# Layer-normalised causal rotary attention with a sigmoid gate and residual

A Trainium2 kernel in raw Bass, and a series of changes to it. Each change is traced through the code, then its result is given.

`plan()` sorts the work of four batches into one list of steps, and each engine walks that list in the same order and acts on the steps that are its own. TensorE makes projections, scores for the maxima, transposed scores, value sums and transposes in eight PSUM banks: three for maxima, two for exponentials, one for `o_ps` and two shared "work" banks taken in turn. VectorE and ScalarE empty the banks, GpSimd does elementwise SBUF work, and queries and keys are split into three bf16 parts that DMAs stack into `qk`. Order between engines comes from semaphores alone: `done_pe` and `taken` count finished and emptied steps per kind, and `count()` gives the value to wait for. The buffer `probs` first serves as the staging area `stage` for raw weights and factors.

## The inputs

The reference program's inputs, by name, type and shape:

~~~text
L0_attn_x: float32 [4, 512, 256]
L0_attn_Wqkv: float32 [768, 256]
L0_attn_bqkv: float32 [768]
L0_attn_Wo: float32 [256, 256]
L0_attn_bo: float32 [256]
L0_ffn_factors: float32 [8, 256, 256]
L0_ffn_bias: float32 [256]
~~~

## The kernel

This version passes the check below.

~~~python
from contextlib import ExitStack
import numpy as np
import concourse.bass as bass
from concourse import mybir
ALU = mybir.AluOpType
ACT = mybir.ActivationFunctionType
AX_X = mybir.AxisListType.X
F32 = mybir.dt.float32
F32R = mybir.dt.float32r
BF16 = mybir.dt.bfloat16
P = 128
B, T, C = 4, 512, 256
H, HD = 16, 16
HALF = HD // 2
RANK = 8
QT = T // P
KC = C // P
Q_PARTS = (0, 0, 1, 1, 0, 2)
K_PARTS = (0, 1, 0, 1, 2, 0)
DOT_ROWS = len(Q_PARTS) * HD
SHIFT_ROWS = 2
ROWS = DOT_ROWS + SHIFT_ROWS
GROUPS = H // 4
PAIRS = H // 2
UNITS = 2
UH = H // UNITS
UR = P // UNITS
UP = PAIRS // UNITS
UG = GROUPS // UNITS
PARITIES = 2
STACK_DMAS = 2 * 2 * len(Q_PARTS)
EPS = 1e-5
MASKED = -1e30
TWO_ONES = float(np.array([0x3F803F80], np.uint32).view(np.float32)[0])
SPLIT_PRODUCTS = ((0, 0), (0, 1), (1, 0))
SCORE_BANKS = 3
EXP_BANKS = 2
WORK_BANKS = 2
X_SLOTS = 3
PROB_SLOTS = 3
MAX_CHUNKS = 11
LEAD = 0.5
EXP_CHUNKS = 5
def max_chunk(group, c):
    h = 4 * group
    if c < 4:
        return 3, [h + c]
    if c < 8:
        return 2, [h + c - 4]
    if c < 10:
        return 1, [h + 2 * (c - 8), h + 2 * (c - 8) + 1]
    return 0, [h, h + 1, h + 2, h + 3]
def exp_chunk(pair, c):
    h = 2 * pair
    if c < 2:
        return [(h + c, 0, 0)]
    if c < 4:
        return [(h + c - 2, 1, 0), (h + c - 2, 3, 3 * P)]
    return [(h, 2, 0), (h + 1, 2, 2 * P)]
def prob_place(head, key_tile):
    for c in range(EXP_CHUNKS):
        for h, j, col in exp_chunk(head // 2, c):
            if (h, j) == (head, key_tile):
                return c, col
def timed(steps, start, end):
    return [(start + (end - start) * n / len(steps), step) for n, step in enumerate(steps)]
def attention_steps(b, u):
    s = []
    for pair in range(u * UP, (u + 1) * UP):
        before = (b * PAIRS + pair) // 2 - 1
        gb, g = before // GROUPS, before % GROUPS
        for c in range(EXP_CHUNKS):
            s.append(("scores", b, pair * EXP_CHUNKS + c))
            if pair % 2 == 0 and before >= 0:
                s += {1: [("values", gb, g)], 3: [("take_o", gb, g)]}.get(c, [])
            if pair % 2 == 1 and before >= 0 and c == 0:
                s.append(("turn_o", gb, g))
    return s
def plan():
    steps = []
    for b in range(B):
        at = float(UNITS * b)
        start, span = {0: (-3.2, 0.3), 1: (-1.3, 0.9), 3: (at - 2.8, 0.8)}.get(b, (at - 3.0, 0.8))
        for share, kind, i in (
                (-0.5, "stats", 0), (-0.4, "rstd", 0), (-0.1, "normalise", 0), (0.0, "turn_x", 0), (0.05, "turn_x", 1),
                (0.15, "project_qk", 0), (0.25, "project_qk", 1), (0.3, "rotate", 0), (0.45, "high", 0),
                (0.5, "rest", 0), (0.5, "project_qk", 2), (0.6, "project_qk", 3), (0.65, "middle", 0),
                (0.7, "low", 0), (0.75, "rotate", 1), (0.9, "high", 1), (0.95, "rest", 1),
                (1.1, "middle", 1), (1.15, "low", 1)):
            steps.append((start + span * share, (kind, b, i)))
        steps.append((start - 0.8 * span if b >= X_SLOTS else -9.0, ("load", b, 0)))
        steps += [(start + 1.2 * span, ("stack", b, u)) for u in range(UNITS)]
        start, span = (at - 1.35, 0.45) if b else (-2.0, 0.15)
        steps += timed([("project_vg", b, t) for t in range(QT)] + [("gate_tanh", b, 0), ("gate", b, 0)],
                       start, start + span)
        for u in range(UNITS):
            unit = at + u
            n = UG * MAX_CHUNKS
            steps += timed([("maxima", b, i) for i in range(u * n, (u + 1) * n)], unit - 1.0 - LEAD, unit - LEAD)
            steps.append((unit - LEAD + 0.02, ("shift", b, u)))
            steps += timed(attention_steps(b, u), unit, unit + 1)
        start = at + UNITS + 0.4
        steps += timed([("turn_y", b, 0), ("turn_y", b, 1), ("project_o", b, 0), ("project_o", b, 1)],
                       start, start + 0.2)
    end = UNITS * B
    g = GROUPS - 1
    steps += timed([("values", B - 1, g), ("take_o", B - 1, g), ("turn_o", B - 1, g)], end, end + 0.1)
    return [step for _, step in sorted(steps, key=lambda s: s[0])]
WORK_KINDS = ("turn_x", "project_qk", "project_vg", "shift", "turn_o", "turn_y", "project_o")
def block_kernel(nc, x, wqk, bqk, wv, wo, factors, bias_rows, cos, sin, out):
    steps = plan()
    seen, nth, work_order = {}, {}, []
    for step in steps:
        seen[step[0]] = seen.get(step[0], 0) + 1
        nth[step] = seen[step[0]]
        if step[0] in WORK_KINDS:
            work_order.append(step)
    work_use = {step: n for n, step in enumerate(work_order)}
    def count(kind, b, i=0):
        return nth[(kind, b, i)]
    with ExitStack() as ctx:
        def sb(name, shape, dt=F32):
            return ctx.enter_context(nc.sbuf_tensor(name, shape, dt))
        def bank(name):
            return ctx.enter_context(nc.psum_tensor(name, [P, 512], F32))
        def sem(name):
            return ctx.enter_context(nc.semaphore(name))
        ident = sb("ident", [P, P])
        ident_bf = sb("ident_bf", [P, P], BF16)
        later_k = sb("later_k", [P, P], BF16)
        later_q = sb("later_q", [P, P], BF16)
        cos_t = sb("cos_t", [P, T])
        sin_t = sb("sin_t", [P, T])
        wqk_sb = sb("wqk_sb", [P, 2, KC, 4 * P], F32R)
        bqk_sb = sb("bqk_sb", [P, 4])
        wvg_sb = sb("wvg_sb", [P, 2, KC, 2 * C], F32R)
        wo_sb = sb("wo_sb", [P, 2, KC, C], F32R)
        bias_sb = sb("bias_sb", [P, 3 * C])
        xbuf = sb("xbuf", [P, X_SLOTS, QT, C])
        stats = sb("stats", [P, QT, 6])
        moments = sb("moments", [P, QT, 2])
        rstd = sb("rstd", [P, QT])
        minus_half = sb("minus_half", [P, QT])
        xn = sb("xn", [P, QT, C])
        gate_t = xn
        xnT = sb("xnT", [P, 2, KC, T], F32R)
        by_cos = sb("by_cos", [P, 2, T])
        by_sin = sb("by_sin", [P, 2, T])
        rotated = sb("rotated", [P, 2, T])
        parts = sb("parts", [P, 2, 3, 2, T], BF16)
        qk = [[sb(f"stack_{n}{i}", [P, H, T], BF16) for n in "qk"] for i in range(2)]
        vaug = sb("vaug", [P, 2, QT, H, HD + 1])
        gate = sb("gate", [P, 2, QT, C])
        rowmax = sb("rowmax", [P, QT, H])
        shift = sb("shift", [UH, SHIFT_ROWS, T], BF16)
        probs = sb("probs", [P, PROB_SLOTS, EXP_CHUNKS, T])
        oT = sb("oT", [P, T])
        rden = sb("rden", [P, QT, 4])
        y = sb("y", [P, QT, C])
        yT = sb("yT", [P, 2, KC, T], F32R)
        result = sb("result", [P, 2, 2, C])
        stage = probs[:, :, :, :].rearrange("p a c t -> p (a c t)")
        fac_end = KC * RANK * C
        fac = stage[:, 0:fac_end].rearrange("p (k r e) -> p k r e", k=KC, r=RANK)
        raw_qk = stage[:, fac_end:fac_end + KC * 4 * P].rearrange("p (k n) -> p k n", k=KC)
        raw_v, raw_o = (stage[:, a:a + KC * C].rearrange("p (k n) -> p k n", k=KC)
                        for a in (fac_end + KC * 4 * P, fac_end + KC * (4 * P + C)))
        score_ps = [bank(f"score_ps{i}") for i in range(SCORE_BANKS)]
        exp_ps = [bank(f"exp_ps{i}") for i in range(EXP_BANKS)]
        o_ps = bank("o_ps")
        work_ps = [bank(f"work_ps{i}") for i in range(WORK_BANKS)]
        s_weights = sem("weights_loaded")
        s_vweights = sem("vg_weights_loaded")
        s_x = [sem(f"x_loaded{i}") for i in range(X_SLOTS)]
        s_consts = sem("constants_built")
        s_pool_own = sem("pool_own")
        s_dve_own = sem("dve_own")
        s_ones = sem("value_ones_set")
        s_k_ones = sem("stack_ones_set")
        s_fac = sem("factors_loaded")
        s_bias = sem("bias_loaded")
        s_factors = sem("factors_summed")
        s_split_high = sem("weights_high")
        s_split = sem("weights_split")
        s_high_x = sem("xnT_high_ready")
        s_high_y = sem("yT_high_ready")
        done_pe = {k: sem(f"pe_{k}") for k in WORK_KINDS + ("maxima", "scores", "values")}
        taken = {k: sem(f"taken_{k}") for k in WORK_KINDS + ("maxima", "scores", "take_o")}
        s_moments = sem("moments_ready")
        s_rstd = sem("rstd_ready")
        s_xn = sem("xn_ready")
        s_rotated = sem("rotated_ready")
        s_high = sem("high_ready")
        s_rest = sem("rest_ready")
        s_middle = sem("middle_ready")
        s_low = sem("low_ready")
        s_stack = [[sem(f"stacked{i}_{u}") for u in range(UNITS)] for i in range(PARITIES)]
        s_shift = [[sem(f"shift_stacked{i}_{u}") for u in range(UNITS)] for i in range(PARITIES)]
        s_gate_t = sem("gate_tanh_ready")
        s_gate = sem("gate_ready")
        s_gated = sem("output_gated")
        s_result = sem("result_ready")
        s_out = [sem(f"out_stored{i}") for i in range(2)]
        x_v = x.rearrange("b (t p) c -> b p t c", p=P)
        out_v = out.rearrange("b (t p) c -> b p t c", p=P)
        def work(step):
            return work_ps[work_use[step] % WORK_BANKS]
        def wait_work_bank(pe, step):
            n = work_use[step] - WORK_BANKS
            if n >= 0:
                before = work_order[n]
                pe.wait_ge(taken[before[0]], nth[before])
        block = ctx.enter_context(nc.Block())
        @block.sync
        def _(sp):
            sp.dma_start(xbuf[:, 0], x_v[0]).then_inc(s_x[0], 16)
            sp.dma_start(raw_qk, wqk.rearrange("(k p) n -> p k n", p=P)).then_inc(s_weights, 16)
            sp.dma_start(bqk_sb[:], bqk).then_inc(s_weights, 16)
            sp.dma_start(cos_t[:], cos).then_inc(s_weights, 16)
            sp.dma_start(sin_t[:], sin).then_inc(s_weights, 16)
            sp.dma_start(raw_v, wv.rearrange("(k p) n -> p k n", p=P)).then_inc(s_vweights, 16)
            sp.dma_start(raw_o, wo.rearrange("(k p) n -> p k n", p=P)).then_inc(s_vweights, 16)
            for k in range(KC):
                sp.dma_start(fac[:, k], factors[:, k * P:(k + 1) * P, :].rearrange("r p e -> p r e")
                             ).then_inc(s_fac, 16)
            sp.dma_start(bias_sb[:], bias_rows).then_inc(s_bias, 16)
            for kind, b, i in steps:
                if kind == "load" and b > 0:
                    if b >= X_SLOTS:
                        sp.wait_ge(s_result, count("project_o", b - X_SLOTS, 1))
                    sp.dma_start(xbuf[:, b % X_SLOTS], x_v[b]).then_inc(s_x[b % X_SLOTS], 16)
                elif kind == "stack":
                    if b >= PARITIES:
                        sp.wait_ge(done_pe["scores"], count("scores", b - PARITIES, (i + 1) * UP * EXP_CHUNKS - 1))
                    for n, numbers in enumerate((Q_PARTS, K_PARTS)):
                        for part, (kept, signal) in enumerate((("high", s_high), ("middle", s_middle), ("low", s_low))):
                            sp.wait_ge(signal, count(kept, b, n))
                            for g in (g for g, number in enumerate(numbers) if number == part):
                                for half in range(2):
                                    row = g * HD + half * HALF
                                    sp.dma_start(qk[b % PARITIES][n][row:row + HALF, i * UH:(i + 1) * UH, :],
                                                 parts[i * UR:(i + 1) * UR, n, part, half, :]
                                                 ).then_inc(s_stack[b % PARITIES][i], 16)
                elif kind == "project_o":
                    n = count(kind, b, i)
                    sp.wait_ge(s_result, n)
                    sp.dma_start(out_v[b, :, 2 * i:2 * i + 2, :], result[:, i]).then_inc(s_out[i], 16)
            for i in range(2):
                sp.wait_ge(s_out[i], 16 * B)
        products = [(k, parts_of) for k in range(KC) for parts_of in SPLIT_PRODUCTS]
        @block.tensor
        def _(pe):
            for step in steps:
                kind, b, i = step
                if kind in WORK_KINDS:
                    wait_work_bank(pe, step)
                    ps = work(step)
                if kind == "turn_x":
                    if b == 0 and i == 0:
                        pe.wait_ge(s_consts, 4)
                    pe.wait_ge(s_xn, count("normalise", b))
                    for t in range(QT):
                        mm = pe.transpose(ps[:, t * P:(t + 1) * P], xn[:, t, i * P:(i + 1) * P], ident[:])
                    mm.then_inc(done_pe[kind], 1)
                elif kind == "project_qk":
                    if b == 0 and i == 0:
                        pe.wait_ge(s_split, 1)
                    pe.wait_ge(taken["turn_x"], count("turn_x", b, KC - 1))
                    for n, (k, (a, m)) in enumerate(products):
                        mm = pe.matmul(ps[:, :], wqk_sb[:, a, k, i * P:(i + 1) * P], xnT[:, m, k, :],
                                       start=(n == 0), stop=(n == len(products) - 1))
                    mm.then_inc(done_pe[kind], 1)
                elif kind == "project_vg":
                    if b == 0 and i == 0:
                        pe.wait_ge(s_split, 4)
                    for n, (k, (a, m)) in enumerate(products):
                        mm = pe.matmul(ps[:, :], xnT[:, a, k, i * P:(i + 1) * P], wvg_sb[:, m, k, :],
                                       start=(n == 0), stop=(n == len(products) - 1))
                    mm.then_inc(done_pe[kind], 1)
                elif kind == "maxima":
                    n = count(kind, b, i)
                    if n > SCORE_BANKS:
                        pe.wait_ge(taken[kind], n - SCORE_BANKS)
                    if i % (UG * MAX_CHUNKS) == 0:
                        unit = i // (UG * MAX_CHUNKS)
                        pe.wait_ge(s_stack[b % PARITIES][unit], 16 * STACK_DMAS * (b // PARITIES + 1))
                    sps = score_ps[(n - 1) % SCORE_BANKS]
                    tile, heads = max_chunk(i // MAX_CHUNKS, i % MAX_CHUNKS)
                    width = (tile + 1) * P
                    for s, h in enumerate(heads):
                        pe.matmul(sps[:, s * width:(s + 1) * width],
                                  qk[b % 2][0][0:DOT_ROWS, h, tile * P:(tile + 1) * P],
                                  qk[b % 2][1][0:DOT_ROWS, h, 0:width], start=(s == 0), stop=False)
                    diagonal = sps[:, 0:len(heads) * width].rearrange("p (h k) -> p h k", k=width)[:, :, tile * P:]
                    mm = pe.matmul(diagonal, ident_bf[:], later_k[:].unsqueeze(1).broadcast_to([P, len(heads), P]), start=False, stop=True)
                    mm.then_inc(done_pe[kind], 1)
                elif kind == "shift":
                    pe.wait_ge(taken["maxima"], count("maxima", b, (i + 1) * UG * MAX_CHUNKS - 1))
                    for t in range(QT):
                        mm = pe.transpose(ps[0:UH, t * P:(t + 1) * P], rowmax[:, t, i * UH:(i + 1) * UH], ident[:])
                    mm.then_inc(done_pe[kind], 1)
                elif kind == "scores":
                    n = count(kind, b, i)
                    if n > EXP_BANKS:
                        pe.wait_ge(taken[kind], n - EXP_BANKS)
                    if i % (UP * EXP_CHUNKS) == 0:
                        unit = i // (UP * EXP_CHUNKS)
                        pe.wait_ge(s_shift[b % PARITIES][unit], 16 * SHIFT_ROWS * (b // PARITIES + 1))
                        if b == 0 and unit == 0:
                            pe.wait_ge(s_k_ones, PARITIES)
                    eps = exp_ps[(n - 1) % EXP_BANKS]
                    blocks = exp_chunk(i // EXP_CHUNKS, i % EXP_CHUNKS)
                    for n, (h, j, col) in enumerate(blocks):
                        pe.matmul(eps[:, col:col + T - j * P],
                                  qk[b % 2][1][0:ROWS, h, j * P:(j + 1) * P],
                                  qk[b % 2][0][0:ROWS, h, j * P:T], start=(n == 0), stop=False)
                    if len(blocks) == 1:
                        diagonal = eps[:, 0:P]
                    else:
                        step_c = blocks[1][2] // P
                        diagonal = eps[:, :].rearrange("p (n q) -> p n q", q=P)[:, 0:step_c + 1:step_c, :]
                    mm = pe.matmul(diagonal, ident_bf[:], later_q[:].unsqueeze(1).broadcast_to([P, len(blocks), P]), start=False, stop=True)
                    mm.then_inc(done_pe[kind], 1)
                elif kind == "values":
                    pe.wait_ge(taken["scores"], (b * PAIRS + 2 * i + 2) * EXP_CHUNKS)
                    n = count(kind, b, i)
                    if n > 1:
                        pe.wait_ge(taken["take_o"], n - 1)
                    if i == 0:
                        pe.wait_ge(taken["project_vg"], count("project_vg", b, QT - 1))
                        if b == 0:
                            pe.wait_ge(s_ones, 2)
                    for j in range(QT):
                        for s in range(4):
                            h = 4 * i + s
                            c, col = prob_place(h, j)
                            slot = (b * PAIRS + h // 2) % PROB_SLOTS
                            mm = pe.matmul(o_ps[32 * s:32 * s + HD + 1, j * P:T], vaug[:, b % 2, j, h, :],
                                           probs[:, slot, c, col:col + T - j * P],
                                           start=(j == 0), stop=(j == QT - 1))
                    mm.then_inc(done_pe[kind], 1)
                elif kind == "turn_o":
                    pe.wait_ge(taken["take_o"], count("take_o", b, i))
                    for t in range(QT):
                        mm = pe.transpose(ps[:, t * P:(t + 1) * P], oT[:, t * P:(t + 1) * P], ident[:])
                    mm.then_inc(done_pe[kind], 1)
                elif kind == "turn_y":
                    pe.wait_ge(taken["turn_o"], count("turn_o", b, GROUPS - 1))
                    for t in range(QT):
                        mm = pe.transpose(ps[:, t * P:(t + 1) * P], y[:, t, i * P:(i + 1) * P], ident[:])
                    mm.then_inc(done_pe[kind], 1)
                elif kind == "project_o":
                    pe.wait_ge(taken["turn_y"], count("turn_y", b, KC - 1))
                    for s in range(2):
                        t = 2 * i + s
                        for n, (k, (a, m)) in enumerate(products):
                            mm = pe.matmul(ps[:, s * C:(s + 1) * C], yT[:, a, k, t * P:(t + 1) * P],
                                           wo_sb[:, m, k, :], start=(n == 0), stop=(n == len(products) - 1))
                    mm.then_inc(done_pe[kind], 1)
        weight_splits = [(raw_qk, wqk_sb[:]), (raw_v, wvg_sb[:, :, :, 0:C]), (raw_o, wo_sb[:]),
                         (fac[:, :, 0, :], wvg_sb[:, :, :, C:])]
        def rotary_step(eng, kind, b, i):
            if kind == "rotate":
                eng.wait_ge(taken["project_qk"], count("project_qk", b, 2 * i + 1))
                n = count("rotate", b, i)
                if n > 1:
                    eng.wait_ge(s_low, n - 1)
                    eng.wait_ge(s_middle, n - 1)
                eng.tensor_tensor(rotated[:, 0, :], by_cos[:, 0, :], by_sin[:, 1, :], ALU.subtract)
                eng.tensor_tensor(rotated[:, 1, :], by_cos[:, 1, :], by_sin[:, 0, :], ALU.add
                                  ).then_inc(s_rotated, 1)
            elif kind == "rest":
                eng.wait_ge(s_high, count("high", b, i))
                eng.tensor_tensor(rotated[:], rotated[:], parts[:, i, 0], ALU.subtract
                                  ).then_inc(s_rest, 1)
            else:
                eng.wait_ge(s_middle, count("middle", b, i))
                eng.tensor_tensor(parts[:, i, 2], rotated[:], parts[:, i, 1], ALU.subtract
                                  ).then_inc(s_low, 1)
        @block.vector
        def _(dve):
            own = [0]
            def after(instruction):
                own[0] += 1
                instruction.then_inc(s_dve_own, 1)
                dve.wait_ge(s_dve_own, own[0])
            def split_low(n):
                raw, split = weight_splits[n]
                dve.wait_ge(s_split_high, n + 1)
                dve.tensor_tensor(split[:, 1], raw, split[:, 0].bitcast(F32), ALU.subtract).then_inc(s_split, 1)
            for step in steps:
                kind, b, i = step
                if kind in WORK_KINDS:
                    ps = work(step)
                if kind == "turn_x":
                    dve.wait_ge(s_high_x, count(kind, b, i))
                    dve.tensor_tensor(xnT[:, 1, i, :], ps[:, :], xnT[:, 0, i, :].bitcast(F32), ALU.subtract
                                      ).then_inc(taken[kind], 1)
                    if b == 0 and i == KC - 1:
                        split_low(1)
                        split_low(2)
                        dve.memset(o_ps[:, :], 0.0).then_inc(s_ones, 1)
                elif kind == "turn_y":
                    dve.wait_ge(s_high_y, count(kind, b, i))
                    dve.tensor_tensor(yT[:, 1, i, :], ps[:, :], yT[:, 0, i, :].bitcast(F32), ALU.subtract
                                      ).then_inc(taken[kind], 1)
                if kind == "stats":
                    dve.wait_ge(s_x[b % X_SLOTS], 16 * (b // X_SLOTS + 1))
                    for t in range(QT):
                        last = dve.bn_stats(stats[:, t, :], xbuf[:, b % X_SLOTS, t, :])
                    after(last)
                    for t in range(QT):
                        last = dve.bn_aggr(moments[:, t, :], stats[:, t, :])
                    last.then_inc(s_moments, 1)
                elif kind == "normalise":
                    dve.wait_ge(s_rstd, count("rstd", b))
                    if b > 0:
                        dve.wait_ge(done_pe["turn_x"], count("turn_x", b - 1, KC - 1))
                        dve.wait_ge(s_gate, b)
                    for t in range(QT):
                        last = dve.tensor_scalar(xn[:, t, :], xbuf[:, b % X_SLOTS, t, :], moments[:, t, 0:1],
                                                 rstd[:, t:t + 1], ALU.subtract, ALU.mult)
                    last.then_inc(s_xn, 1)
                    if b == 0:
                        dve.memset(vaug[:, :, :, :, HD:HD + 1], 1.0).then_inc(s_ones, 1)
                        split_low(0)
                elif kind == "project_qk":
                    n = count(kind, b, i)
                    dve.wait_ge(done_pe[kind], n)
                    if n > 2 and i % 2 == 0:
                        dve.wait_ge(s_rotated, n // 2)
                    dve.scalar_tensor_tensor(out=by_cos[:, i % 2, :], in0=ps[:, :], scalar=bqk_sb[:, i:i + 1],
                                             in1=cos_t[:], op0=ALU.add, op1=ALU.mult)
                    dve.scalar_tensor_tensor(out=by_sin[:, i % 2, :], in0=ps[:, :], scalar=bqk_sb[:, i:i + 1],
                                             in1=sin_t[:], op0=ALU.add, op1=ALU.mult
                                             ).then_inc(taken[kind], 1)
                elif kind == "project_vg":
                    dve.wait_ge(done_pe[kind], count(kind, b, i))
                    if b == 0 and i == 0:
                        dve.wait_ge(s_bias, 16)
                    if b >= 2 and i == 0:
                        dve.wait_ge(done_pe["values"], (b - 1) * GROUPS)
                        dve.wait_ge(s_result, count("project_o", b - 2, 1))
                    dve.tensor_tensor(vaug[:, b % 2, i, :, 0:HD],
                                      ps[:, 0:C].rearrange("p (h d) -> p h d", h=H),
                                      bias_sb[:, 0:C].rearrange("p (h d) -> p h d", h=H), ALU.add)
                    dve.scalar_tensor_tensor(out=gate[:, b % 2, i, :], in0=ps[:, C:2 * C],
                                             scalar=float(RANK) ** -0.5, in1=bias_sb[:, C:2 * C],
                                             op0=ALU.mult, op1=ALU.add).then_inc(taken[kind], 1)
                elif kind in ("rotate", "rest", "low") and b == 0:
                    rotary_step(dve, kind, b, i)
                    if kind == "low" and i == 0:
                        split_low(3)
                elif kind == "maxima":
                    dve.wait_ge(done_pe[kind], count(kind, b, i))
                    if b > 0 and i % (UG * MAX_CHUNKS) == 0:
                        unit = i // (UG * MAX_CHUNKS)
                        dve.wait_ge(done_pe["shift"], count("shift", b - 1, unit))
                    sps = score_ps[(count(kind, b, i) - 1) % SCORE_BANKS]
                    tile, heads = max_chunk(i // MAX_CHUNKS, i % MAX_CHUNKS)
                    width = (tile + 1) * P
                    dve.tensor_reduce(rowmax[:, tile, heads[0]:heads[0] + len(heads)],
                                      sps[:, 0:len(heads) * width].rearrange("p (h k) -> p h k", k=width),
                                      AX_X, ALU.max).then_inc(taken[kind], 1)
                elif kind == "shift":
                    n = count(kind, b, i)
                    dve.wait_ge(done_pe[kind], n)
                    if n > 1:
                        n -= 2
                        dve.wait_ge(s_shift[n // UNITS % PARITIES][n % UNITS],
                                    16 * SHIFT_ROWS * (n // UNITS // PARITIES + 1))
                    after(dve.tensor_scalar(shift[:, 0, :], ps[0:UH, :], -1.0, None, ALU.mult))
                    dve.scalar_tensor_tensor(out=shift[:, 1, :], in0=ps[0:UH, :], scalar=-1.0,
                                             in1=shift[:, 0, :], op0=ALU.mult, op1=ALU.subtract
                                             ).then_inc(taken[kind], 1)
                elif kind == "turn_o":
                    n = count(kind, b, i)
                    dve.wait_ge(done_pe[kind], n)
                    if i == 0 and b > 0:
                        dve.wait_ge(done_pe["turn_y"], count("turn_y", b - 1, KC - 1))
                    o = ps[:, :].rearrange("p (t h d) -> p t h d", t=QT, h=4)
                    after(dve.reciprocal(rden[:], o[:, :, :, HD]))
                    dve.tensor_tensor(y[:, :, 4 * HD * i:4 * HD * (i + 1)].rearrange("p t (h d) -> p t h d", h=4),
                                      o[:, :, :, 0:HD],
                                      rden[:].unsqueeze(3).broadcast_to([P, QT, 4, HD]), ALU.mult
                                      ).then_inc(taken[kind], 1)
                    if n < B * GROUPS:
                        dve.wait_ge(taken[kind], n)
                elif kind == "project_o":
                    dve.wait_ge(done_pe[kind], count(kind, b, i))
                    if b > 0:
                        dve.wait_ge(s_out[i], 16 * b)
                    for s in range(2):
                        r = dve.tensor_tensor(result[:, i, s, :], ps[:, s * C:(s + 1) * C], bias_sb[:, 2 * C:],
                                              ALU.add)
                    r.then_inc(taken[kind], 1)
        @block.scalar
        def _(act):
            def split_high(n):
                raw, split = weight_splits[n]
                act.activation(split[:, 0], raw, ACT.Copy).then_inc(s_split_high, 1)
            act.wait_ge(s_weights, 64)
            split_high(0)
            act.wait_ge(s_vweights, 32)
            split_high(1)
            split_high(2)
            for step in steps:
                kind, b, i = step
                if kind in WORK_KINDS:
                    ps = work(step)
                if kind == "turn_x":
                    act.wait_ge(done_pe[kind], count(kind, b, i))
                    if b > 0 and i == 0:
                        act.wait_ge(done_pe["project_qk"], count("project_qk", b - 1, 3))
                        act.wait_ge(done_pe["project_vg"], count("project_vg", b - 1, QT - 1))
                    act.activation(xnT[:, 0, i, :], ps[:, :], ACT.Copy).then_inc(s_high_x, 1)
                elif kind == "high":
                    n = count(kind, b, i)
                    act.wait_ge(s_rotated, n)
                    if b > 0:
                        for u in range(UNITS):
                            act.wait_ge(s_stack[(b - 1) % PARITIES][u],
                                        16 * STACK_DMAS * ((b - 1) // PARITIES + 1))
                    act.activation(parts[:, i, 0], rotated[:], ACT.Copy).then_inc(s_high, 1)
                elif kind == "middle":
                    act.wait_ge(s_rest, count(kind, b, i))
                    act.activation(parts[:, i, 1], rotated[:], ACT.Copy).then_inc(s_middle, 1)
                    if b == 0 and i == 0:
                        act.wait_ge(s_factors, 1)
                        split_high(3)
                elif kind == "gate_tanh":
                    act.wait_ge(taken["project_vg"], count("project_vg", b, QT - 1))
                    act.wait_ge(done_pe["turn_x"], count("turn_x", b, KC - 1))
                    act.activation(gate_t[:], gate[:, b % 2], ACT.Tanh, scale=0.5).then_inc(s_gate_t, 1)
                elif kind == "scores":
                    n = count(kind, b, i)
                    act.wait_ge(done_pe[kind], n)
                    pair = b * PAIRS + i // EXP_CHUNKS
                    if b == 0 and i == 0:
                        act.wait_ge(s_split, 4)
                    if pair >= PROB_SLOTS and i % EXP_CHUNKS == 0:
                        act.wait_ge(done_pe["values"], (pair - PROB_SLOTS) // 2 + 1)
                    act.activation(probs[:, pair % PROB_SLOTS, i % EXP_CHUNKS, :],
                                   exp_ps[(n - 1) % EXP_BANKS][:, :], ACT.Exp, scale=float(HD) ** -0.5
                                   ).then_inc(taken[kind], 1)
                elif kind == "shift":
                    act.wait_ge(taken["shift"], count("shift", b, i))
                    for r in range(SHIFT_ROWS):
                        act.dma_start(qk[b % PARITIES][0][DOT_ROWS + r:DOT_ROWS + r + 1, i * UH:(i + 1) * UH, :],
                                      shift[:, r, :]).then_inc(s_shift[b % PARITIES][i], 16)
                elif kind == "take_o":
                    n = count(kind, b, i)
                    act.wait_ge(done_pe["values"], n)
                    if n > 1:
                        act.wait_ge(done_pe["turn_o"], n - 1)
                    act.activation(oT[:], o_ps[:, :], ACT.Copy).then_inc(taken[kind], 1)
                elif kind == "turn_y":
                    act.wait_ge(done_pe[kind], count(kind, b, i))
                    if b > 0 and i == 0:
                        act.wait_ge(done_pe["project_o"], count("project_o", b - 1, 1))
                    act.activation(yT[:, 0, i, :], ps[:, :], ACT.Copy).then_inc(s_high_y, 1)
        @block.gpsimd
        def _(pool):
            own = [0]
            def after(instruction):
                own[0] += 1
                instruction.then_inc(s_pool_own, 1)
                pool.wait_ge(s_pool_own, own[0])
            after(pool.memset(ident[:], 0.0))
            pool.affine_select(out=ident[:], in_=ident[:], compare_op=ALU.not_equal, fill=1.0, base=0,
                               pattern=[[-1, P]], channel_multiplier=1).then_inc(s_consts, 1)
            pool.wait_ge(s_consts, 1)
            pool.tensor_copy(ident_bf[:], ident[:]).then_inc(s_consts, 1)
            pool.memset(later_k[:], 0.0)
            after(pool.memset(later_q[:], 0.0))
            pool.affine_select(out=later_k[:], in_=later_k[:], compare_op=ALU.is_ge, fill=MASKED, base=0,
                               pattern=[[-1, P]], channel_multiplier=1).then_inc(s_consts, 1)
            pool.affine_select(out=later_q[:], in_=later_q[:], compare_op=ALU.is_ge, fill=MASKED, base=0,
                               pattern=[[1, P]], channel_multiplier=-1).then_inc(s_consts, 1)
            after(pool.memset(minus_half[:], -0.5))
            def set_up():
                pool.wait_ge(s_fac, 16 * KC)
                half = RANK // 2
                while half > 1:
                    after(pool.tensor_tensor(fac[:, :, 0:half, :], fac[:, :, 0:half, :],
                                             fac[:, :, half:2 * half, :], ALU.add))
                    half //= 2
                pool.tensor_tensor(fac[:, :, 0, :], fac[:, :, 0, :], fac[:, :, 1, :],
                                   ALU.add).then_inc(s_factors, 1)
                pool.wait_ge(s_factors, 1)
                for n in range(PARITIES):
                    pool.memset(qk[n][1][DOT_ROWS:ROWS, :, :].bitcast(F32), TWO_ONES).then_inc(s_k_ones, 1)
                    pool.wait_ge(s_k_ones, n + 1)
            for kind, b, i in steps:
                if kind == "rstd":
                    pool.wait_ge(s_moments, b + 1)
                    if b > 0:
                        pool.wait_ge(s_xn, count("normalise", b - 1))
                    after(pool.tensor_scalar(rstd[:], moments[:, :, 1], EPS, None, ALU.add))
                    pool.tensor_tensor(rstd[:], rstd[:], minus_half[:], ALU.pow).then_inc(s_rstd, 1)
                    if b == 0:
                        set_up()
                elif kind in ("rotate", "rest", "low") and b > 0:
                    rotary_step(pool, kind, b, i)
                elif kind == "gate":
                    pool.wait_ge(s_gate_t, b + 1)
                    after(pool.tensor_scalar(gate_t[:], gate_t[:], 0.5, 0.5, ALU.mult, ALU.add))
                    pool.tensor_tensor(gate[:, b % 2], gate[:, b % 2], gate_t[:], ALU.mult
                                       ).then_inc(s_gate, 1)
                elif kind == "project_o":
                    n = count(kind, b, i)
                    pool.wait_ge(taken[kind], n)
                    pool.wait_ge(s_gate, b + 1)
                    pool.tensor_tensor(result[:, i], result[:, i], gate[:, b % 2, 2 * i:2 * i + 2, :],
                                       ALU.mult).then_inc(s_gated, 1)
                    pool.wait_ge(s_gated, n)
                    pool.tensor_tensor(result[:, i], result[:, i], xbuf[:, b % X_SLOTS, 2 * i:2 * i + 2, :],
                                       ALU.add).then_inc(s_result, 1)
def rope_tables():
    p = np.arange(HALF, dtype=np.float32)
    theta = np.power(np.float32(10000.0), -np.float32(2.0) ** p / np.float32(HD)).astype(np.float32)
    pos = np.arange(1, T + 1, dtype=np.float32)
    angle = (np.tile(np.repeat(theta, UH), UNITS)[:, None] * pos[None, :]).astype(np.float32)
    return np.cos(angle.astype(np.float64)).astype(np.float32), np.sin(angle.astype(np.float64)).astype(np.float32)
def kernel(L0_attn_x, L0_attn_Wqkv, L0_attn_bqkv, L0_attn_Wo, L0_attn_bo, L0_ffn_factors, L0_ffn_bias):
    import concourse.bacc as bacc
    from concourse.bass_utils import run_bass_kernel_spmd as run
    w = np.ascontiguousarray(L0_attn_Wqkv)
    bqkv = np.ascontiguousarray(L0_attn_bqkv)
    order = np.arange(2 * C).reshape(2, UNITS, UH, 2, HALF).transpose(0, 3, 1, 4, 2).reshape(-1)
    cos, sin = rope_tables()
    arrays = {
        "x": np.ascontiguousarray(L0_attn_x),
        "wqk": np.ascontiguousarray(w[order].T),
        "bqk": np.ascontiguousarray(bqkv[order].reshape(4, P).T),
        "wv": np.ascontiguousarray(w[2 * C:].T),
        "wo": np.ascontiguousarray(np.asarray(L0_attn_Wo).T),
        "factors": np.ascontiguousarray(L0_ffn_factors),
        "bias_rows": np.ascontiguousarray(np.broadcast_to(
            np.concatenate([bqkv[2 * C:], np.asarray(L0_ffn_bias), np.asarray(L0_attn_bo)]), (P, 3 * C))),
        "cos": cos,
        "sin": sin,
    }
    nc = bacc.Bacc("TRN2", target_bir_lowering=False, num_devices=1)
    args = [nc.dram_tensor(n, a.shape, mybir.dt.from_np(a.dtype), kind="ExternalInput").ap()
            for n, a in arrays.items()]
    out = nc.dram_tensor("out", (B, T, C), F32, kind="ExternalOutput").ap()
    block_kernel(nc, *args, out)
    return run(nc, [arrays], core_ids=[0]).results[0]["out"]
~~~

## The check

Each version is built for the chip and then run in the instruction-level simulator with its race detector on. The run must end, and the outputs must be finite and agree with the reference within bounds. A version can fail by a data race (a PSUM bank conflict among them), a semaphore race, a deadlock, NaN or inf, wrong values, a read of memory that it has not written, or a refusal by the build. The simulator fills memory that was never written with NaN and refuses most reads of bytes that still belong to an earlier tile.

## Change 1, to the kernel above

~~~diff
--- before.py
+++ after.py
@@ -189,6 +189,7 @@
         s_moments = sem("moments_ready")
         s_rstd = sem("rstd_ready")
         s_xn = sem("xn_ready")
+        s_tables = sem("times_tables")
         s_rotated = sem("rotated_ready")
         s_high = sem("high_ready")
         s_rest = sem("rest_ready")
@@ -363,6 +364,12 @@
             if kind == "rotate":
                 eng.wait_ge(taken["project_qk"], count("project_qk", b, 2 * i + 1))
                 n = count("rotate", b, i)
+                if b > 0:
+                    tables = [t[:].unsqueeze(1).broadcast_to([P, 2, T]) for t in (cos_t, sin_t)]
+                    eng.tensor_tensor(by_sin[:], by_cos[:], tables[1], ALU.mult).then_inc(s_tables, 1)
+                    eng.wait_ge(s_tables, 2 * (n - UNITS) - 1)
+                    eng.tensor_tensor(by_cos[:], by_cos[:], tables[0], ALU.mult).then_inc(s_tables, 1)
+                    eng.wait_ge(s_tables, 2 * (n - UNITS))
                 if n > 1:
                     eng.wait_ge(s_low, n - 1)
                     eng.wait_ge(s_middle, n - 1)
@@ -424,7 +431,7 @@
                     if b == 0:
                         dve.memset(vaug[:, :, :, :, HD:HD + 1], 1.0).then_inc(s_ones, 1)
                         split_low(0)
-                elif kind == "project_qk":
+                elif kind == "project_qk" and b == 0:
                     n = count(kind, b, i)
                     dve.wait_ge(done_pe[kind], n)
                     if n > 2 and i % 2 == 0:
@@ -514,6 +521,13 @@
                         act.wait_ge(done_pe["project_qk"], count("project_qk", b - 1, 3))
                         act.wait_ge(done_pe["project_vg"], count("project_vg", b - 1, QT - 1))
                     act.activation(xnT[:, 0, i, :], ps[:, :], ACT.Copy).then_inc(s_high_x, 1)
+                elif kind == "project_qk" and b > 0:
+                    n = count(kind, b, i)
+                    act.wait_ge(done_pe[kind], n)
+                    if i % 2 == 0:
+                        act.wait_ge(s_rotated, n // 2)
+                    act.activation(by_cos[:, i % 2, :], ps[:, :], ACT.Identity, bias=bqk_sb[:, i:i + 1]
+                                   ).then_inc(taken[kind], 1)
                 elif kind == "high":
                     n = count(kind, b, i)
                     act.wait_ge(s_rotated, n)
~~~

For batches after the first, ScalarE now writes the biased `project_qk` result into `by_cos`, and `rotary_step` on GpSimd multiplies it by the tables, counting on a new semaphore `s_tables`. Two things are to be checked: whether the `s_tables` waits order the read of `by_cos` into `by_sin` before its in-place overwrite, and whether ScalarE's `s_rotated` wait is satisfiable and protects `by_cos` until `rotate` has read it.

On GpSimd `n = count("rotate", b, i)` equals 2b + i + 1, since the plan lists the batches' rotates one after another: 3 and 4 for the second batch, 8 at the end. Each of these steps adds two to `s_tables`. At n = 3 the waits are for 1 and 2, at n = 4 for 3 and 4. The first therefore needs this step's `by_sin` product complete before `by_cos` is overwritten, and the second needs the overwrite complete before the subtract and add read both buffers.

ScalarE's `n` is 4b + i + 1. At i = 0 it waits for `s_rotated` at 2b, every earlier batch's rotates. At i = 2 it waits for 2b + 1, `rotate` (b, 0), which precedes it in the plan and itself waits only on earlier steps. `s_rotated` rises on the add. The Trainium skill's GPSIMD Engine Reference has each core finish its share of one instruction before the next, so the subtract's read is over too. Steps i = 1 and 3 follow those waits on ScalarE's queue. `taken["project_qk"]` still rises once per step, and GpSimd waits for it before reading.

Verdict: it passes the check.

Result: the version passed the check.

## Change 2, on top of change 1

~~~diff
--- before.py
+++ after.py
@@ -431,7 +431,7 @@
                     if b == 0:
                         dve.memset(vaug[:, :, :, :, HD:HD + 1], 1.0).then_inc(s_ones, 1)
                         split_low(0)
-                elif kind == "project_qk" and b == 0:
+                elif kind == "project_qk":
                     n = count(kind, b, i)
                     dve.wait_ge(done_pe[kind], n)
                     if n > 2 and i % 2 == 0:
~~~

The vector engine's `project_qk` branch loses its `b == 0` condition and so runs for every batch, beside the ScalarE branch for `b > 0`. Two things are to be checked: whether `taken["project_qk"]` rises exactly once per `project_qk` step, as its waiters count, and whether every write to `by_cos` and `by_sin` is ordered against the other engines' accesses to them.

For `b > 0` both branches end in `.then_inc(taken[kind], 1)`, the vector engine's after its `by_sin` write and ScalarE's after its `by_cos` write. `taken["project_qk"]` thus climbs by two per step. Step (1, 0) alone can lift it from 4 to 6, the value `rotate` (1, 0) expects only after step (1, 1). That miscount takes effect only once one of the two engines has finished step (1, 0).

The step itself comes earlier. Twelve work uses precede it (two `turn_x`, four `project_qk`, four `project_vg`, two `turn_x`), so `ps` is `work_ps[0]` on both engines. With n = 5, each waits for `done_pe[kind]` at 5 and `s_rotated` at 2, and neither waits for the other. The vector engine's last wait on ScalarE is `s_high_x` for `turn_x` (1, 1), one activation earlier.

So the Identity activation and the first `scalar_tensor_tensor` may read one bank together over 128 partitions. The Trainium skill's PSUM page counts two engines' simultaneous reads of one bank and quadrant as a collision. The same pair also writes `by_cos[:, 0, :]` unordered, but that lies behind the operand read.

Verdict: it fails with a data race.

Result: the version failed with a data race.

~~~text
PsumBankConflict: PSUM bank conflict (core 0): DVE READ(work_ps0) and the earlier Activation READ(work_ps0) both use PSUM bank 6, partitions 0-31, and nothing orders them: the earlier instruction is Activation instruction #14 and engine DVE is only synchronized with Activation instructions through #13. Two engines may not access one 2048-byte PSUM bank within the same 32-partition quadrant at the same time, reads included and whether or not their bytes overlap (here partitions 0-127 on Activation and 0-127 on DVE): the bank is one single-ported RAM per partition and the hardware does not arbitrate. On trn2 the NEFF runs to completion and NRT reports TRAINIUM_NC_ERROR_TYPE_PSUM_COLLISION (NRT_EXEC_COMPLETED_WITH_ERR, code 1004), a colliding read can return corrupted data and a colliding Activation or DVE write is mostly dropped; measured for every pairing of a PE write, an Activation read or write and a DVE read or write in one block, clean across quadrants and across banks. Order the two with a semaphore wait, or put them on different banks. (neuron-cc's scheduler fences such pairs, in a pass concourse does not run; Tile serializes the accesses to each PSUM bank.)
[cut]
~~~

## Change 3, to the kernel above

~~~diff
--- before.py
+++ after.py
@@ -448,9 +448,9 @@
                                              scalar=float(RANK) ** -0.5, in1=bias_sb[:, C:2 * C],
                                              op0=ALU.mult, op1=ALU.add).then_inc(taken[kind], 1)
                 elif kind in ("rotate", "rest", "low") and b == 0:
+                    if kind == "low" and i == 1:
+                        split_low(3)
                     rotary_step(dve, kind, b, i)
-                    if kind == "low" and i == 0:
-                        split_low(3)
                 elif kind == "maxima":
                     dve.wait_ge(done_pe[kind], count(kind, b, i))
                     if b > 0 and i % (UG * MAX_CHUNKS) == 0:
~~~

For the first batch, the vector engine now runs `split_low(3)` just before the second `low` step instead of just after the first. Two things are to be checked: whether the fourth `s_split_high` increment can arrive without any vector work queued behind `split_low(3)`, and whether the waits for `s_split` to reach 4 still cover its write of `wvg_sb` and its read of `fac`.

The fourth `s_split_high` comes from `split_high(3)` in ScalarE's `middle` (0, 0). That needs `s_rest` at 1, from the vector engine's `rest` (0, 0), and `s_factors` at 1, from GpSimd's `set_up()`, which waits for `s_fac` at 32 and its own sums. On the vector engine the order is now `low` (0, 0), `rotate` (0, 1), `rest` (0, 1), `split_low(3)`, `low` (0, 1). Everything the fourth increment needs from that engine is ahead of `split_low(3)`, so the wait for 4 is met.

`split_low(3)` reads `fac[:, :, 0, :]` and the high half in `wvg_sb`, writes the low half, and adds one to `s_split`. Splits 0, 1 and 2 were issued at `normalise` and `turn_x` of the first batch, so the total still reaches 4. TensorE waits for 4 at `project_vg` (0, 0), before reading `wvg_sb`. ScalarE waits for 4 at `scores` (0, 0), before its first write to `probs`, the memory under `fac`. In the plan `low` (0, 1) stands at -2.855 and `project_vg` (0, 0) at -2.0, so neither waiter is needed by the split.

Verdict: it passes the check.

Result: the version passed the check.
